# A change to a kernel

A Trainium2 kernel in Tile for eight cores. Each change is traced through the code before it is run; then its result is given, and at the end why.

## The inputs

From the reference program:

~~~python
kernel_name = 'mk_adj_ffn_d1_adj_r2_728968'
~~~

The reference program's inputs, by name, type and shape, before any split over the cores:

~~~text
x: bfloat16 [1354, 128]
adj: bfloat16 [1354, 1354]
L0_gnn_W1: bfloat16 [64, 128]
L0_gnn_W2: bfloat16 [64, 64]
L0_gnn_W3: bfloat16 [64, 128]
L0_gnn_U1: bfloat16 [2, 128, 128]
L0_gnn_U2: bfloat16 [2, 128, 128]
L0_gnn_ln_g: bfloat16 [128]
L0_gnn_ln_b: bfloat16 [128]
L0_ffn_Wr: bfloat16 [128, 64]
L0_ffn_br: bfloat16 [64]
L0_ffn_W1: bfloat16 [64, 128, 256]
L0_ffn_b1: bfloat16 [64, 256]
L0_ffn_W2: bfloat16 [64, 256, 128]
L0_ffn_b2: bfloat16 [64, 128]
~~~

## The kernel

This version passes the check below. Parts that the changes do not touch are left out, as marked.

~~~python
import math
from contextlib import ExitStack
from concourse import mybir
import concourse.bass as bass
BF = mybir.dt.bfloat16
F32 = mybir.dt.float32
F32R = mybir.dt.float32r
I32 = mybir.dt.int32
AL = mybir.AluOpType
AF = mybir.ActivationFunctionType
AX = mybir.AxisListType
N = 1354
R = 170
H = 85
NC_ = 16
D = 128
E = 64
CAP = 32
PW = 510
NIT = 11
KS = 40
NEG = -1e30
MAGIC = 12582912.0
T_LO = -math.log(10.0 * N) - 0.002
T_HI = 0.02
def input_shard_spec():
    return {}
def kernel(tc, ins, outs):
    nc = tc.nc
    out = outs[0]
    x = ins["x"]
    adj = ins["adj"]
    V = nc.vector
    S = nc.scalar
    G = nc.gpsimd
    PE = nc.tensor
    S.preload_act_table_set("natural_log_exp_and_others")
    pid = nc.sync.partition_id()
    with ExitStack() as es0:
        sb = es0.enter_context(tc.sbuf_pool(name="sb", bufs=1))
        ps = es0.enter_context(tc.psum_pool(name="ps", bufs=1))
        att_stack = ExitStack()
        at = att_stack.enter_context(tc.sbuf_pool(name="att", bufs=1))
        moe_pool = []
        def sbt(shape, dt, name):
            return sb.tile(shape, dt, name=name)
        def att(shape, dt, name):
            return at.tile(shape, dt, name=name)
        def moe(shape, dt, name):
            return moe_pool[0].tile(shape, dt, name=name)
        def psmall(shape, dt=F32):
            return ps.tile(shape, dt, name="psm", tag="psm", bufs=4)
        xall = att([H, NC_, D], BF, "xall")
        xown = sbt([H, 2, D], BF, "xown")
        adjo = att([H, 2, N], BF, "adjo")
        r0 = pid * R
        rlast = nc.s_assert_within(pid * R + 164 - (pid // 7) * 6, 0, N - 6)
        G.memset(xall[:, 15, :], 0.0)
        w1g = sbt([64, 128], BF, "w1g")
        w2g = sbt([64, 64], BF, "w2g")
        w3g = sbt([64, 128], BF, "w3g")
        nc.scalar.dma_start(out=xall[:, 0:8, :], in_=x[0:680, :].rearrange("(c p) d -> p c d", p=H))
        nc.sync.dma_start(out=xown[:, 0, :], in_=x[bass.ds(r0, H), :])
        nc.sync.dma_start(out=xown[0:79, 1, :], in_=x[bass.ds(r0 + H, 79), :])
        nc.sync.dma_start(out=xown[79:85, 1, :], in_=x[bass.ds(rlast, 6), :])
        nc.gpsimd.dma_start(out=xall[:, 8:15, :], in_=x[680:1275, :].rearrange("(c p) d -> p c d", p=H))
        nc.gpsimd.dma_start(out=xall[0:79, 15, :], in_=x[1275:N, :])
        nc.scalar.dma_start(out=w1g[:], in_=ins["L0_gnn_W1"][:, :])
        nc.scalar.dma_start(out=w2g[:], in_=ins["L0_gnn_W2"][:, :])
        nc.scalar.dma_start(out=w3g[:], in_=ins["L0_gnn_W3"][:, :])
        nc.sync.dma_start(out=adjo[:, 0, :], in_=adj[bass.ds(r0, H), :])
        nc.sync.dma_start(out=adjo[0:79, 1, :], in_=adj[bass.ds(r0 + H, 79), :])
        nc.sync.dma_start(out=adjo[79:85, 1, :], in_=adj[bass.ds(rlast, 6), :])
        u1 = sbt([128, 2, 128], BF, "u1")
        u2 = sbt([128, 2, 128], BF, "u2")
        nc.sync.dma_start(out=u1[:], in_=ins["L0_gnn_U1"].rearrange("n o d -> o n d"))
        nc.sync.dma_start(out=u2[:], in_=ins["L0_gnn_U2"].rearrange("n o d -> o n d"))
        lng = sbt([H, D], BF, "lng")
        lnb = sbt([H, D], BF, "lnb")
        nc.sync.dma_start(out=lng[:], in_=ins["L0_gnn_ln_g"][:].partition_broadcast(H))
        nc.sync.dma_start(out=lnb[:], in_=ins["L0_gnn_ln_b"][:].partition_broadcast(H))
        wr = sbt([D, E], BF, "wr")
        br = sbt([1, E], BF, "br")
        b1 = sbt([E, 256], BF, "b1")
        b2 = sbt([E, D], BF, "b2")
        nc.sync.dma_start(out=wr[:], in_=ins["L0_ffn_Wr"][:, :])
        nc.sync.dma_start(out=br[:], in_=ins["L0_ffn_br"].rearrange("(o e) -> o e", o=1))
        nc.sync.dma_start(out=b1[:], in_=ins["L0_ffn_b1"][:, :])
        nc.sync.dma_start(out=b2[:], in_=ins["L0_ffn_b2"][:, :])
        fw1 = sbt([D, E, 256], BF, "fw1")
        fw2 = sbt([D, E, 2, D], BF, "fw2")
        for q in range(4):
            es = slice(q * 16, (q + 1) * 16)
            nc.sync.dma_start(out=fw1[:, es, :], in_=ins["L0_ffn_W1"][es].rearrange("e d h -> d e h"))
        idf = sbt([128, 128], F32, "idf")
        idb = sbt([128, 128], BF, "idb")
        G.memset(idf[:], 0.0)
        G.affine_select(out=idf[:], in_=idf[:], compare_op=AL.not_equal, fill=1.0, base=0,
# ... lines 99 to 104 left out
        rowm = sbt([1, 126], BF, "rowm")
        colm = sbt([1, PW], BF, "colm")
# ... lines 107 to 121 left out
        for k in range(-2, 3):
            G.affine_select(out=bsum[:], in_=bsum[:], compare_op=AL.not_equal, fill=1.0, base=42 * k,
                            pattern=[[-1, 126]], channel_multiplier=1)
        G.tensor_scalar(hsum[:], bsum[:], 0.5, None, AL.mult)
        def ln_small(src3, nch, name):
            st = sb.tile([H, nch, 6], F32, name=name + "st")
            mv = sb.tile([H, nch, 2], F32, name=name + "mv")
            for c in range(nch):
                V.bn_stats(out=st[:, c, :], in_=src3[:, c, :])
            for c in range(nch):
                V.bn_aggr(out=mv[:, c, :], in_=st[:, c, :])
            rs = sb.tile([H, nch], F32, name=name + "rs")
            S.activation(rs[:], mv[:, :, 1], AF.Ln, bias=epsb[0:H, :])
            S.activation(rs[:], rs[:], AF.Exp, scale=-0.5)
            return mv, rs
        def ln_apply(dst, src3, mv, rs, nch):
            for c in range(nch):
                V.tensor_scalar(dst[:, c, :], src3[:, c, :], mv[:, c, 0:1], rs[:, c:c + 1], AL.subtract, AL.mult)
        def to_T(src3, name):
            pt = psmall([128, R])
            for h in range(2):
                PE.transpose(pt[:, h * H:(h + 1) * H], src3[:, h, :], idf[0:H, 0:H])
            t = sbt([128, R], F32R, name)
            V.tensor_copy(t[:], pt[:])
            return t
        def to_Tb(src3, name):
            pt = psmall([128, 2, H + 1], BF)
            for h in range(2):
                PE.transpose(pt[:, h, 0:H], src3[:, h, 0:128], idb[0:H, 0:H])
            t = sbt([128, R], BF, name)
            S.copy(t[:].rearrange("p (h i) -> p h i", h=2), pt[:, :, 0:H])
            return t
        Xo = sbt([H, 2, D], F32, "Xo")
        mvo, rso = ln_small(xown, 2, "lo")
        ln_apply(Xo, xown, mvo, rso, 2)
        Xn = att([H, NC_, D], F32, "Xn")
        XT = att([128, NC_ * H], F32R, "XT")
        for q in range(2):
            c0 = q * 8
            st = sbt([H, 8, 6], F32, f"st{q}")
            for c in range(8):
                V.bn_stats(out=st[:, c, :], in_=xall[:, c0 + c, :])
            mean = sbt([H, 8], F32, f"mean{q}")
            dm = sbt([H, 8], F32, f"dm{q}")
# ... lines 166 to 171 left out
            V.tensor_add(vv[:], vv[:], dm[:])
            S.activation(rs[:], vv[:], AF.Ln, bias=epsb[0:H, :], scale=1.0 / 128)
            S.activation(rs[:], rs[:], AF.Exp, scale=-0.5)
            V.tensor_add(mean[:], st[:, :, 1], st[:, :, 4])
            V.tensor_scalar(mean[:], mean[:], 0.5, None, AL.mult)
            V.scalar_tensor_tensor(nb[:], mean[:], -1.0, rs[:], AL.mult, AL.mult)
            for c in range(8):
                if c % 8 in (2, 5, 7):
                    S.activation(Xn[:, c0 + c, :], xall[:, c0 + c, :], AF.Identity, bias=nb[:, c:c + 1],
                                 scale=rs[:, c:c + 1])
                else:
                    V.tensor_scalar(Xn[:, c0 + c, :], xall[:, c0 + c, :], mean[:, c:c + 1], rs[:, c:c + 1],
                                    AL.subtract, AL.mult)
        w1f = att([64, 128], F32, "w1f")
        w2f = att([64, 64], F32, "w2f")
        w3f = att([64, 128], F32, "w3f")
        G.tensor_copy(w2f[:], w2g[:])
        G.tensor_copy(w3f[:], w3g[:])
        G.tensor_copy(w1f[:], w1g[:])
        pp = psmall([64, 128])
        PE.matmul(pp[:], lhsT=w2f[:], rhs=w3f[:], start=True, stop=True)
        pf = att([64, 128], F32, "pf")
        S.copy(pf[:], pp[:])
        pm = psmall([128, 128])
        PE.matmul(pm[:], lhsT=w1f[:], rhs=pf[:], start=True, stop=True)
        Mr = sbt([128, 128], F32R, "Mr")
        S.copy(Mr[:], pm[:])
        XoT = to_T(Xo, "XoT")
        for q in range(4):
            pt = psmall([128, 4 * H])
            for k in range(4):
                c = q * 4 + k
                PE.transpose(pt[:, k * H:(k + 1) * H], Xn[:, c, :], idf[0:H, 0:H])
            (S.copy if q % 2 else V.tensor_copy)(XT[:, q * 4 * H:(q + 1) * 4 * H], pt[:])
        AT = att([H, 18, R], BF, "AT")
        eA = att([128, N], F32, "eA")
        eB = att([126, PW], F32, "eB")
        uA = att([128, NC_ * H], BF, "uA")
        uB = att([126, PW], BF, "uB")
        jA = att([128, N], BF, "jA")
        jB = att([126, PW], BF, "jB")
        jC = att([126, PW], BF, "jC")
        totA = att([128, 1], F32, "totA")
        sBp = att([126, 1], F32, "sBp")
        G.memset(uA[:, N:], 0.0)
        QB = [att([128, 3, 126], F32R, f"QB{i}") for i in range(2)]
        for i in range(2):
            G.memset(QB[i][:].bitcast(F32), 0.0)
        def logits(step, QsrcT, XTall):
            pq = psmall([128, R])
            PE.matmul(pq[:], lhsT=Mr[:], rhs=QsrcT[:], start=True, stop=True)
            QT = att([128, 128], F32R, f"QT{step}")
            V.tensor_copy(QT[:], pq[:, 0:128])
            for p in range(3):
                S.copy(QB[step][:, p, p * 42:(p + 1) * 42], pq[:, 128:R])
            lA = ps.tile([128, 3, 512], F32, name="lA")
            lB = ps.tile([126, 512], F32, name="lB")
            for b in range(3):
                w = min(512, N - b * 512)
                PE.matmul(lA[:, b, 0:w], lhsT=QT[:], rhs=XTall[:, b * 512:b * 512 + w], start=True, stop=True)
            for p in range(3):
                w = min(PW, N - p * PW)
                PE.matmul(lB[:, 0:w], lhsT=QB[step][:, p, :], rhs=XTall[:, p * PW:p * PW + w],
                          start=(p == 0), stop=False)
            PE.matmul(lB[:, 0:PW], lhsT=rowm[:], rhs=colm[:], start=False, stop=True)
            return lA[:].rearrange("p a b -> p (a b)"), lB
        def dense(tag):
            def wt(shape, name, dt=F32):
                return att(shape, dt, tag + name)
            psB = psmall([126, 1])
            PE.matmul(psB[:], lhsT=bsum[:], rhs=sBp[:], start=True, stop=True)
            T = wt([128, 2], "T")
            V.memset(T[:], 1.0)
            V.tensor_scalar(T[:, 0:1], totA[:], 0.9, None, AL.mult)
            V.tensor_scalar(T[0:126, 1:2], psB[:], 0.9, None, AL.mult)
            tau = wt([128, 2], "tau")
            stB = wt([126, 2], "stB")
            FA = wt([128, NIT], "FA")
            rB = wt([126, NIT, 2], "rB")
            cA = wt([128, 1], "cA")
            cB = wt([126, 1], "cB")
            t0 = math.exp(0.5 * (T_LO + T_HI))
            V.memset(tau[:], t0)
            V.memset(stB[:, 0:1], 1.0 / t0)
            V.tensor_scalar(stB[:, 1:2], T[0:126, 1:2], 1.0 / t0, None, AL.mult)
            half = 0.5 * (T_HI - T_LO)
            for n in range(NIT):
                half *= 0.5
                r = math.exp(half)
                S.activation(jB[:], eB[:], AF.Relu, bias=neg1[0:126, :], scale=stB[:, 0:1],
                             accum_out=rB[:, n, 0:1])
                S.activation(jC[:], eB[:], AF.Sign, bias=neg1[0:126, :], scale=stB[:, 0:1],
                             accum_out=rB[:, n, 1:2])
                V.scalar_tensor_tensor(jA[:], eA[:], tau[:, 0:1], eA[:], AL.is_ge, AL.mult,
                                       accum_out=FA[:, n:n + 1])
                V.tensor_scalar(cA[:], FA[:, n:n + 1], T[:, 0:1], r - 1.0 / r, AL.is_ge, AL.mult)
                V.scalar_tensor_tensor(tau[:, 0:1], cA[:], 1.0 / r, tau[:, 0:1], AL.add, AL.mult)
                pF = psmall([126, 1])
                PE.matmul(pF[:], lhsT=ones1[:, 0:126], rhs=c765[:], start=True, stop=False)
                PE.matmul(pF[:], lhsT=bsum[:], rhs=rB[:, n, 0:1], start=False, stop=False)
                PE.matmul(pF[:], lhsT=hsum[:], rhs=rB[:, n, 1:2], start=False, stop=True)
                V.tensor_scalar(cB[:], pF[:], stB[:, 1:2], 1.0 / r - r, AL.is_ge, AL.mult)
                V.scalar_tensor_tensor(stB[:], cB[:].to_broadcast([126, 2]), r, stB[:], AL.add, AL.mult)
            rf = math.exp(half)
            V.reciprocal(tau[0:126, 1:2], stB[:, 0:1])
            lo = wt([128, 2], "lo_")
            hi = wt([128, 2], "hi_")
            V.tensor_scalar(lo[:], tau[:], 1.0 / rf, None, AL.mult)
            V.tensor_scalar(hi[:], tau[:], rf, None, AL.mult)
            hb = wt([126, 2], "hb")
            V.scalar_tensor_tensor(jB[:], eB[:], hi[0:126, 1:2], eB[:], AL.is_ge, AL.mult, accum_out=hb[:, 0:1])
            V.scalar_tensor_tensor(uB[:], eB[:], lo[0:126, 1:2], eB[:], AL.is_ge, AL.mult, accum_out=hb[:, 1:2])
            pF = psmall([126, 2])
            PE.matmul(pF[:], lhsT=bsum[:], rhs=hb[:], start=True, stop=True)
            HL = wt([128, 2, 2], "HL")
            tmp = wt([128, NIT], "tmp")
            tm2 = wt([128, NIT + 1], "tm2")
            V.memset(HL[:], 1.0)
            V.scalar_tensor_tensor(tmp[:], FA[:], T[:, 0:1], FA[:], AL.is_lt, AL.mult)
# ... lines 291 to 294 left out
            V.tensor_reduce(HL[:, 1, 0:1], tm2[:], axis=AX.X, op=AL.min)
            V.tensor_copy(HL[0:126, :, 1], pF[:])
            B = wt([128, 2], "B")
            m = wt([128, 2], "m")
            rt = wt([128, 2], "rt")
            f = wt([128, 2], "f")
            V.tensor_sub(B[:], HL[:, 1, :], HL[:, 0, :])
            V.tensor_scalar(B[:], B[:], 1e-30, None, AL.max)
            V.reciprocal(rt[:], tau[:])
            V.tensor_mul(m[:], B[:], rt[:])
            V.tensor_scalar(m[:], m[:], MAGIC, MAGIC, AL.add, AL.subtract)
            V.tensor_scalar(m[:], m[:], 1.0, None, AL.max)
            V.reciprocal(rt[:], B[:])
            V.tensor_sub(f[:], T[:], HL[:, 0, :])
            V.tensor_mul(f[:], f[:], rt[:])
            V.tensor_mul(f[:], f[:], m[:])
            V.tensor_scalar(f[:], f[:], 0.4999, None, AL.add)
            V.tensor_scalar(f[:], f[:], MAGIC, MAGIC, AL.add, AL.subtract)
            V.reciprocal(rt[:], m[:])
            V.tensor_mul(f[:], f[:], rt[:])
            V.tensor_scalar(f[:], f[:], 1.0, 0.0, AL.min, AL.max)
            V.tensor_scalar(jC[:], eB[:], hi[0:126, 1:2], f[0:126, 1:2], AL.is_ge, AL.max)
            V.tensor_mul(uB[:], uB[:], jC[:])
            for a, b in ((0, 8 * H), (8 * H, N)):
                V.scalar_tensor_tensor(uA[:, a:b], eA[:, a:b], lo[:, 0:1], eA[:, a:b], AL.is_ge, AL.mult)
                V.tensor_scalar(jA[:, a:b], eA[:, a:b], hi[:, 0:1], f[:, 0:1], AL.is_ge, AL.max)
                V.tensor_mul(uA[:, a:b], uA[:, a:b], jA[:, a:b])
        def a_times_v(vcol, dst):
            pB = psmall([H, 6, 128], BF)
            for c in range(6):
                PE.transpose(pB[:, c, 0:126], uB[:, c * H:(c + 1) * H], idb[0:126, 0:126])
            for p in range(3):
                (V.tensor_copy if p == 1 else S.copy)(AT[:, p * 6:(p + 1) * 6, 128:R],
                                                      pB[:, :, p * 42:(p + 1) * 42])
            for q in range(4):
                pA = psmall([H, 4, 128], BF)
                for k in range(4):
                    c = q * 4 + k
                    PE.transpose(pA[:, k, :], uA[:, c * H:(c + 1) * H], idb[:])
                (S.copy if q % 2 else V.tensor_copy)(AT[:, q * 4:(q + 1) * 4, 0:128], pA[:])
            for h in range(2):
                po = psmall([H, 132])
                for c in range(NC_):
                    PE.matmul(po[:, 0:129], lhsT=AT[:, c, h * H:(h + 1) * H], rhs=vcol(c),
                              start=(c == 0), stop=(c == NC_ - 1))
                rs = sb.tile([H, 1], F32, name=f"ars{h}")
                V.tensor_scalar(rs[:], po[:, 128:129], 1e-12, None, AL.max)
                V.reciprocal(rs[:], rs[:])
                if h:
                    V.tensor_scalar(dst[:, h, :], po[:, 0:128], rs[:], None, AL.mult)
                else:
                    S.mul(dst[:, h, :], po[:, 0:128], rs[:])
        lAf, lB = logits(0, XoT, XT)
        CA = att([128, 16, 8], F32, "CA")
        CB = att([126, 6, 8], F32, "CB")
        SL = att([128, 2, KS + 1], F32, "SL")
        ES = att([128, 2, KS + 1], F32, "ES")
        nm = att([128, 2], F32, "nm")
        nm3 = att([126, 1], F32, "nm3")
        V.memset(SL[:], 0.0)
        V.memset(ES[:], 1.0)
        for s in range(6):
            V.max(CB[:, s, :], lB[:, s * H:(s + 1) * H])
        pcb = psmall([42, 3, 48])
        for p in range(3):
# ... lines 360 to 367 left out
        V.max(SL[:, 0, 0:8], cA_)
        V.tensor_scalar(nm[:, 0:1], SL[:, 0, 0:1], -1.0, None, AL.mult)
        S.activation(eA[:], lAf[:, 0:N], AF.Exp, bias=nm[:, 0:1], accum_out=totA[:])
        V.max(SL[0:42, 1, 0:8], pcf)
        V.tensor_scalar(nm[0:42, 1:2], SL[0:42, 1, 0:1], -1.0, None, AL.mult)
# ... lines 373 to 403 left out
        for k in range(2):
            V.tensor_scalar(nk[:, k, :], cs[:, k, :], T1[:, k:k + 1], 1e30, AL.is_ge, AL.mult)
        V.tensor_add(mn[:], nk[:], ES[:, :, 0:KS])
        V.tensor_reduce(lo1[:], mn[:], axis=AX.X, op=AL.min)
        V.tensor_scalar(lo1[:], lo1[:], 1.0 - 2e-6, None, AL.mult)
        plo = psmall([126, 1])
        PE.matmul(plo[:], lhsT=bsum[0:42, :], rhs=lo1[0:42, 1:2], start=True, stop=True)
        lo3 = att([126, 1], F32, "lo3")
        V.tensor_copy(lo3[:], plo[:])
        V.scalar_tensor_tensor(uB[:], eB[:], lo3[:], eB[:], AL.is_ge, AL.mult)
        V.tensor_tensor(mk[:, :, 0:KS], nk[:], ES[:, :, 0:KS], AL.min)
        V.tensor_copy(mk[:, :, KS:], ES[:, :, KS - 1:KS + 1])
        V.tensor_reduce(m3[:], mk[:], axis=AX.X, op=AL.max)
        V.tensor_tensor(fl[:], m3[:], lo1[:], AL.is_ge)
        pfl = psmall([1, 1])
        PE.matmul(pfl[:], lhsT=fl[:, 0:1], rhs=onec[:], start=True, stop=False)
        PE.matmul(pfl[:], lhsT=fl[0:42, 1:2], rhs=onec[0:42, :], start=False, stop=True)
        fli = att([1, 1], I32, "fli")
        S.copy(fli[:], pfl[:])
        for a, b in ((0, 8 * H), (8 * H, N)):
            V.scalar_tensor_tensor(uA[:, a:b], eA[:, a:b], lo1[:, 0:1], eA[:, a:b], AL.is_ge, AL.mult)
        V1 = att([H, NC_, 132], BF, "V1")
        G.memset(V1[:, :, 128:132], 1.0)
        G.tensor_copy(V1[:, :, 0:128], Xn[:])
        Vo = att([H, 2, 132], BF, "Vo")
        G.memset(Vo[:, :, 128:132], 1.0)
        G.tensor_copy(Vo[:, :, 0:128], Xo[:])
        pay = att([128, 2, 2, 132], BF, "pay")
        G.memset(pay[:], 1.0)
        adjT = att([H, NC_, R], BF, "adjT")
        G.memset(adjT[:, 15, :], 0.0)
        for q in range(4):
            for h in range(2):
                pt = psmall([H, 4, H + 1], BF)
                for k in range(4):
                    c = q * 4 + k
                    w = H if c < 15 else 79
                    PE.transpose(pt[0:w, k, 0:H], adjo[:, h, c * H:c * H + w], idb[0:H, 0:H])
                if q < 3:
                    S.copy(adjT[:, q * 4:q * 4 + 4, h * H:(h + 1) * H], pt[:, :, 0:H])
                else:
                    S.copy(adjT[:, 12:15, h * H:(h + 1) * H], pt[:, 0:3, 0:H])
                    S.copy(adjT[0:79, 15, h * H:(h + 1) * H], pt[0:79, 3, 0:H])
        rrow = sbt([H, 2], F32, "rrow")
        def rstep(vcol, Vown, dst, first):
            for h in range(2):
                pr = psmall([H, 132])
                for c in range(NC_):
                    PE.matmul(pr[:, 0:129], lhsT=adjT[:, c, h * H:(h + 1) * H], rhs=vcol(c),
                              start=(c == 0), stop=False)
                PE.matmul(pr[:, 0:129], lhsT=idb[0:H, 0:H], rhs=Vown[:, h, 0:129], start=False, stop=True)
                if first:
                    V.reciprocal(rrow[:, h:h + 1], pr[:, 128:129])
                S.mul(dst[:, h, 0:128], pr[:, 0:128], rrow[:, h:h + 1])
        Xf1 = pay[0:H, 0, :, :]
        rstep(lambda c: V1[:, c, 0:129], Vo, Xf1, True)
        nov = nc.values_load(fli[:], min_val=0, max_val=170)
        with tc.If(nov > 0):
            dense("d1")
        Xa1 = sbt([H, 2, D], F32, "Xa1")
        a_times_v(lambda c: V1[:, c, 0:129], Xa1)
        XaT = to_T(Xa1, "XaT")
        G.tensor_copy(pay[0:H, 1, :, 0:128], Xa1[:])
        everyT = att([128, 8, R], F32R, "everyT")
        everyP = att([128, 8, 2, 2, 132], BF, "everyP")
        grp = [list(range(8))]
        with tc.collective(replica_groups=grp, shared_outs=[everyT[:], everyP[:]], sems=2) as cc:
            s0, s1 = cc.sems
            n0 = cc.remote_dma_broadcast_einops(everyT[:], XaT[:], remote_sem=s0, repeat="R p f -> S p R f")
            n1 = cc.remote_dma_broadcast_einops(
                everyP[:].rearrange("p r a b c -> p r (a b c)"), pay[:].rearrange("p a b c -> p (a b c)"),
                remote_sem=s1, repeat="R p f -> S p R f")
            cc.wait_inc(s0, n0, acquire=[everyT[:]])
            cc.wait_inc(s1, n1, acquire=[everyP[:]])
        G.tensor_copy(fw2[0:1, :, :, 0:1].rearrange("p e k o -> p (e k o)"), everyP[0:1, 0, 0, 0, 0:128])
        for q in range(4):
            es = slice(q * 16, (q + 1) * 16)
            for k in range(2):
                nc.sync.dma_start(out=fw2[:, es, k, :],
                                  in_=ins["L0_ffn_W2"][es, k * 128:(k + 1) * 128, :].rearrange("e h o -> h e o"))
        lAf, lB = logits(1, XaT, everyT[:].rearrange("p r f -> p (r f)"))
        mB = att([126, 1], F32, "mB")
        V.reduce_max(mB[:], lB[:, 0:PW], axis=AX.X)
        pmx = psmall([42, 3])
        for p in range(3):
# ... lines 489 to 491 left out
        V.reduce_max(nm2[0:42, 1:2], pmx[:], axis=AX.X, negate=True)
        S.activation(eA[:], lAf[:, 0:N], AF.Exp, bias=nm2[:, 0:1], accum_out=totA[:])
        pnm = psmall([126, 1])
        PE.matmul(pnm[:], lhsT=bsum[0:42, :], rhs=nm2[0:42, 1:2], start=True, stop=True)
        V.tensor_copy(nm3[:], pnm[:])
        S.activation(eB[:], lB[:, 0:PW], AF.Exp, bias=nm3[:], accum_out=sBp[:])
        dense("d2")
        Xf2 = sbt([H, 2, D], BF, "Xf2")
        rstep(lambda c: everyP[0:H, c // 2, 0, c % 2, 0:129], Xf1, Xf2, False)
        UT = sbt([128, 4, 128], BF, "UT")
        pu = psmall([128, 4, 128], BF)
        for i, (u, n) in enumerate(((u1, 0), (u2, 0), (u1, 1), (u2, 1))):
            PE.transpose(pu[:, i, :], u[:, n, :], idb[:])
        S.copy(UT[:], pu[:])
        Xf1T = to_Tb(Xf1, "Xf1T")
        Xa1T = sbt([128, R], BF, "Xa1T")
        G.tensor_copy(Xa1T[:], XaT[:].bitcast(F32))
        Xf2T = to_Tb(Xf2, "Xf2T")
        xb = sbt([H, 2, D], F32, "xb")
        for h in range(2):
            G.tensor_tensor(xb[:, h, :], xown[:, h, :], lnb[:], AL.add)
        tri = sbt([H, H], BF, "tri")
        G.memset(tri[:], 1.0)
        G.affine_select(out=tri[:], in_=tri[:], compare_op=AL.is_gt, fill=0.0, base=0,
# ... lines 516 to 523 left out
        G.affine_select(out=ind[:], in_=ind[:], compare_op=AL.not_equal, fill=1.0, base=0,
                        pattern=[[-1, E], [0, CAP]], channel_multiplier=1)
# ... lines 526 to 529 left out
        wrf = sbt([D, E], F32, "wrf")
        G.tensor_copy(wrf[:], wr[:])
        brf = sbt([1, E], F32, "brf")
        G.tensor_copy(brf[:], br[:])
        Xa2 = sbt([H, 2, D], BF, "Xa2")
        a_times_v(lambda c: everyP[0:H, c // 2, 1, c % 2, 0:129], Xa2)
        Xa2T = to_Tb(Xa2, "Xa2T")
        hh = sbt([H, 2, D], F32, "hh")
        for h in range(2):
            pz = psmall([H, D])
            for i, t in enumerate((Xf1T, Xa1T, Xf2T, Xa2T)):
                PE.matmul(pz[:], lhsT=t[:, h * H:(h + 1) * H], rhs=UT[:, i, :],
                          start=(i == 0), stop=(i == 3))
            V.tensor_add(hh[:, h, :], pz[:], Xo[:, h, :])
        mvh, rsh = ln_small(hh, 2, "lh")
        ln_apply(hh, hh, mvh, rsh, 2)
        x1 = sbt([H, 2, D], F32, "x1")
        V.tensor_tensor(hh[:], hh[:], lng[:].rearrange("p (o d) -> p o d", o=1).to_broadcast([H, 2, D]), AL.mult)
        V.tensor_add(x1[:], xb[:], hh[:])
        att_stack.close()
        moe_pool.append(es0.enter_context(tc.sbuf_pool(name="moe", bufs=1, reuse_waits="tile")))
        y = sbt([H, 2, D], F32, "y")
        mvy, rsy = ln_small(x1, 2, "ly")
        ln_apply(y, x1, mvy, rsy, 2)
        pt = psmall([128, R])
        for h in range(2):
            PE.transpose(pt[:, h * H:(h + 1) * H], y[:, h, :], idf[0:H, 0:H])
        yT = sbt([128, R], F32, "yT")
        V.tensor_copy(yT[:], pt[:])
        yb = sbt([H, 2, D], BF, "yb")
        S.copy(yb[:], y[:])
        pl = psmall([H, 2, E])
        for h in range(2):
            PE.matmul(pl[:, h, :], lhsT=yT[:, h * H:(h + 1) * H], rhs=wrf[:], start=True, stop=False)
            PE.matmul(pl[:, h, :], lhsT=ones1[:, 0:H], rhs=brf[:], start=False, stop=True)
        m8 = sbt([H, 2, 8], F32, "m8")
# ... lines 566 to 575 left out
        pr = psmall([H, 2, E])
# ... lines 577 to 580 left out
        P = moe([H, 2, CAP, E], BF, "P")
# ... lines 582 to 611 left out
        Y = moe([128, 16, D], BF, "Y")
        GT = moe([128, 18, R], BF, "GT")
# ... lines 614 to 660 left out
        with tc.If(nov2 > 0):
# ... lines 662 to 667 left out
            for k in range(2):
                pb = psmall([128, E], BF)
                PE.transpose(pb[:], b1[:, k * 128:(k + 1) * 128], idb[0:E, 0:E])
                V.tensor_copy(b1f[:, k, :], pb[:])
            ht = moe([128, 2, R], BF, "ht")
            for e in range(E):
                for k in range(2):
                    ph = psmall([128, R])
                    PE.matmul(ph[:], lhsT=fw1[:, e, k * 128:(k + 1) * 128], rhs=yTb[:], start=True, stop=True)
                    S.activation(ht[:, k, :], ph[:], AF.Relu, bias=b1f[:, k, e:e + 1])
                for h in range(2):
                    po = psmall([H, D])
                    for k in range(2):
                        PE.matmul(po[:], lhsT=ht[:, k, h * H:(h + 1) * H], rhs=fw2[:, e, k, :],
                                  start=(k == 0), stop=(k == 1))
                    V.scalar_tensor_tensor(acc[:, h, :], po[:], gov[:, h, e:e + 1], acc[:, h, :], AL.mult, AL.add)
            V.tensor_copy(fin[0:H, :, :], acc[:])
        everyO = sbt([128, 8, 2 * D], BF, "everyO")
        with tc.collective(replica_groups=grp, shared_outs=[everyO[:]], sems=1) as cc:
            (s0,) = cc.sems
            n0 = cc.remote_dma_broadcast_einops(everyO[:], fin[:].rearrange("p h d -> p (h d)"), remote_sem=s0,
                                                repeat="R p f -> S p R f")
            cc.wait_inc(s0, n0, acquire=[everyO[:]])
        eo = everyO[:].rearrange("p r (h d) -> p (r h) d", h=2)
        nc.sync.dma_start(out=out[0:1275, :].rearrange("(c p) d -> p c d", p=H), in_=eo[0:H, 0:15, :])
        nc.scalar.dma_start(out=out[1275:N, :], in_=eo[0:79, 15, :])
~~~

## The check

Each version is built for the chip and then run in the instruction-level simulator with its race detector on. The run must end, and the outputs must be finite and agree with the reference within bounds. A version can fail by a data race, a semaphore race, a deadlock, NaN or inf, wrong values, a read of memory that it has not written, or a refusal by the build. The simulator fills memory that was never written with NaN and refuses most reads of bytes that still belong to an earlier tile. Tile gives a tile its slot at its first write; tiles of one tag take their slots in the order in which the code first writes them, while other ready work may be reordered; a deadlock over slots is found when the kernel is built.

## Change 1, to the kernel above

~~~diff
--- before.py
+++ after.py
@@ -34,7 +34,6 @@
     S = nc.scalar
     G = nc.gpsimd
     PE = nc.tensor
-    S.preload_act_table_set("natural_log_exp_and_others")
     pid = nc.sync.partition_id()
     with ExitStack() as es0:
         sb = es0.enter_context(tc.sbuf_pool(name="sb", bufs=1))
@@ -49,28 +48,31 @@
         def moe(shape, dt, name):
             return moe_pool[0].tile(shape, dt, name=name)
         def psmall(shape, dt=F32):
-            return ps.tile(shape, dt, name="psm", tag="psm", bufs=4)
+            return ps.tile(shape, dt, name="psm", tag="psm", bufs=3)
+        def pback(shape, dt=F32):
+            return ps.tile(shape, dt, name="pbk", tag="pbk", bufs=1)
         xall = att([H, NC_, D], BF, "xall")
         xown = sbt([H, 2, D], BF, "xown")
         adjo = att([H, 2, N], BF, "adjo")
         r0 = pid * R
         rlast = nc.s_assert_within(pid * R + 164 - (pid // 7) * 6, 0, N - 6)
-        G.memset(xall[:, 15, :], 0.0)
         w1g = sbt([64, 128], BF, "w1g")
         w2g = sbt([64, 64], BF, "w2g")
         w3g = sbt([64, 128], BF, "w3g")
-        nc.scalar.dma_start(out=xall[:, 0:8, :], in_=x[0:680, :].rearrange("(c p) d -> p c d", p=H))
-        nc.sync.dma_start(out=xown[:, 0, :], in_=x[bass.ds(r0, H), :])
-        nc.sync.dma_start(out=xown[0:79, 1, :], in_=x[bass.ds(r0 + H, 79), :])
-        nc.sync.dma_start(out=xown[79:85, 1, :], in_=x[bass.ds(rlast, 6), :])
-        nc.gpsimd.dma_start(out=xall[:, 8:15, :], in_=x[680:1275, :].rearrange("(c p) d -> p c d", p=H))
-        nc.gpsimd.dma_start(out=xall[0:79, 15, :], in_=x[1275:N, :])
-        nc.scalar.dma_start(out=w1g[:], in_=ins["L0_gnn_W1"][:, :])
+        V.memset(xall[:, 14:16, :], 0.0)
+        nc.scalar.dma_start(out=xall[:, 0:8, :].rearrange("p (r h) d -> p r h d", h=2),
+                            in_=x[0:4 * R, :].rearrange("(r p h) d -> p r h d", p=H, h=2))
+        nc.sync.dma_start(out=xall[:, 8:14, :].rearrange("p (r h) d -> p r h d", h=2),
+                          in_=x[4 * R:7 * R, :].rearrange("(r p h) d -> p r h d", p=H, h=2))
+        nc.sync.dma_start(out=xall[0:82, 14:16, :], in_=x[7 * R:N, :].rearrange("(p h) d -> p h d", h=2))
         nc.scalar.dma_start(out=w2g[:], in_=ins["L0_gnn_W2"][:, :])
         nc.scalar.dma_start(out=w3g[:], in_=ins["L0_gnn_W3"][:, :])
-        nc.sync.dma_start(out=adjo[:, 0, :], in_=adj[bass.ds(r0, H), :])
-        nc.sync.dma_start(out=adjo[0:79, 1, :], in_=adj[bass.ds(r0 + H, 79), :])
-        nc.sync.dma_start(out=adjo[79:85, 1, :], in_=adj[bass.ds(rlast, 6), :])
+        nc.scalar.dma_start(out=w1g[:], in_=ins["L0_gnn_W1"][:, :])
+        S.preload_act_table_set("natural_log_exp_and_others")
+        nc.sync.dma_start(out=xown[0:82, :, :], in_=x[bass.ds(r0, 164), :].rearrange("(p h) d -> p h d", h=2))
+        nc.sync.dma_start(out=xown[82:85, :, :], in_=x[bass.ds(rlast, 6), :].rearrange("(p h) d -> p h d", h=2))
+        nc.sync.dma_start(out=adjo[0:82, :, :], in_=adj[bass.ds(r0, 164), :].rearrange("(p h) d -> p h d", h=2))
+        nc.sync.dma_start(out=adjo[82:85, :, :], in_=adj[bass.ds(rlast, 6), :].rearrange("(p h) d -> p h d", h=2))
         u1 = sbt([128, 2, 128], BF, "u1")
         u2 = sbt([128, 2, 128], BF, "u2")
         nc.sync.dma_start(out=u1[:], in_=ins["L0_gnn_U1"].rearrange("n o d -> o n d"))
@@ -142,15 +144,25 @@
             for h in range(2):
                 PE.transpose(pt[:, h * H:(h + 1) * H], src3[:, h, :], idf[0:H, 0:H])
             t = sbt([128, R], F32R, name)
-            V.tensor_copy(t[:], pt[:])
+            V.tensor_copy(t[:].rearrange("d (p h) -> d h p", h=2), pt[:].rearrange("d (h p) -> d h p", h=2))
             return t
-        def to_Tb(src3, name):
-            pt = psmall([128, 2, H + 1], BF)
+        def to_Tb(src3, name, alloc):
+            pt = alloc([128, 2, H + 1], BF)
             for h in range(2):
                 PE.transpose(pt[:, h, 0:H], src3[:, h, 0:128], idb[0:H, 0:H])
             t = sbt([128, R], BF, name)
             S.copy(t[:].rearrange("p (h i) -> p h i", h=2), pt[:, :, 0:H])
             return t
+        w1f = att([64, 128], F32, "w1f")
+        G.tensor_copy(w1f[:], w1g[:])
+        pp = psmall([64, 128])
+        PE.matmul(pp[:], lhsT=w2g[:], rhs=w3g[:], start=True, stop=True)
+        pf = att([64, 128], F32, "pf")
+        S.copy(pf[:], pp[:])
+        pm = psmall([128, 128])
+        PE.matmul(pm[:], lhsT=w1f[:], rhs=pf[:], start=True, stop=True)
+        Mr = sbt([128, 128], F32R, "Mr")
+        S.copy(Mr[:], pm[:])
         Xo = sbt([H, 2, D], F32, "Xo")
         mvo, rso = ln_small(xown, 2, "lo")
         ln_apply(Xo, xown, mvo, rso, 2)
@@ -182,27 +194,15 @@
                 else:
                     V.tensor_scalar(Xn[:, c0 + c, :], xall[:, c0 + c, :], mean[:, c:c + 1], rs[:, c:c + 1],
                                     AL.subtract, AL.mult)
-        w1f = att([64, 128], F32, "w1f")
-        w2f = att([64, 64], F32, "w2f")
-        w3f = att([64, 128], F32, "w3f")
-        G.tensor_copy(w2f[:], w2g[:])
-        G.tensor_copy(w3f[:], w3g[:])
-        G.tensor_copy(w1f[:], w1g[:])
-        pp = psmall([64, 128])
-        PE.matmul(pp[:], lhsT=w2f[:], rhs=w3f[:], start=True, stop=True)
-        pf = att([64, 128], F32, "pf")
-        S.copy(pf[:], pp[:])
-        pm = psmall([128, 128])
-        PE.matmul(pm[:], lhsT=w1f[:], rhs=pf[:], start=True, stop=True)
-        Mr = sbt([128, 128], F32R, "Mr")
-        S.copy(Mr[:], pm[:])
         XoT = to_T(Xo, "XoT")
         for q in range(4):
             pt = psmall([128, 4 * H])
             for k in range(4):
                 c = q * 4 + k
                 PE.transpose(pt[:, k * H:(k + 1) * H], Xn[:, c, :], idf[0:H, 0:H])
-            (S.copy if q % 2 else V.tensor_copy)(XT[:, q * 4 * H:(q + 1) * 4 * H], pt[:])
+            (S.copy if q % 2 else V.tensor_copy)(
+                XT[:, q * 4 * H:(q + 1) * 4 * H].rearrange("d (r p h) -> d r h p", r=2, h=2),
+                pt[:].rearrange("d (r h p) -> d r h p", r=2, h=2))
         AT = att([H, 18, R], BF, "AT")
         eA = att([128, N], F32, "eA")
         eB = att([126, PW], F32, "eB")
@@ -218,22 +218,22 @@
         for i in range(2):
             G.memset(QB[i][:].bitcast(F32), 0.0)
         def logits(step, QsrcT, XTall):
+            lA = ps.tile([128, 3, 512], F32, name="lA")
+            lB = ps.tile([126, 512], F32, name="lB")
+            PE.matmul(lB[:, 0:PW], lhsT=rowm[:], rhs=colm[:], start=True, stop=False)
             pq = psmall([128, R])
             PE.matmul(pq[:], lhsT=Mr[:], rhs=QsrcT[:], start=True, stop=True)
             QT = att([128, 128], F32R, f"QT{step}")
             V.tensor_copy(QT[:], pq[:, 0:128])
             for p in range(3):
                 S.copy(QB[step][:, p, p * 42:(p + 1) * 42], pq[:, 128:R])
-            lA = ps.tile([128, 3, 512], F32, name="lA")
-            lB = ps.tile([126, 512], F32, name="lB")
             for b in range(3):
                 w = min(512, N - b * 512)
                 PE.matmul(lA[:, b, 0:w], lhsT=QT[:], rhs=XTall[:, b * 512:b * 512 + w], start=True, stop=True)
             for p in range(3):
                 w = min(PW, N - p * PW)
                 PE.matmul(lB[:, 0:w], lhsT=QB[step][:, p, :], rhs=XTall[:, p * PW:p * PW + w],
-                          start=(p == 0), stop=False)
-            PE.matmul(lB[:, 0:PW], lhsT=rowm[:], rhs=colm[:], start=False, stop=True)
+                          start=False, stop=(p == 2))
             return lA[:].rearrange("p a b -> p (a b)"), lB
         def dense(tag):
             def wt(shape, name, dt=F32):
@@ -250,6 +250,7 @@
             rB = wt([126, NIT, 2], "rB")
             cA = wt([128, 1], "cA")
             cB = wt([126, 1], "cB")
+            qB = wt([126, 1], "qB")
             t0 = math.exp(0.5 * (T_LO + T_HI))
             V.memset(tau[:], t0)
             V.memset(stB[:, 0:1], 1.0 / t0)
@@ -270,8 +271,9 @@
                 PE.matmul(pF[:], lhsT=ones1[:, 0:126], rhs=c765[:], start=True, stop=False)
                 PE.matmul(pF[:], lhsT=bsum[:], rhs=rB[:, n, 0:1], start=False, stop=False)
                 PE.matmul(pF[:], lhsT=hsum[:], rhs=rB[:, n, 1:2], start=False, stop=True)
-                V.tensor_scalar(cB[:], pF[:], stB[:, 1:2], 1.0 / r - r, AL.is_ge, AL.mult)
-                V.scalar_tensor_tensor(stB[:], cB[:].to_broadcast([126, 2]), r, stB[:], AL.add, AL.mult)
+                G.tensor_scalar(cB[:], pF[:], stB[:, 1:2], 1.0 / r - r, AL.is_ge, AL.mult)
+                G.tensor_scalar(qB[:], cB[:], r, None, AL.add)
+                G.tensor_scalar(stB[:], stB[:], qB[:], None, AL.mult)
             rf = math.exp(half)
             V.reciprocal(tau[0:126, 1:2], stB[:, 0:1])
             lo = wt([128, 2], "lo_")
@@ -322,7 +324,7 @@
         def a_times_v(vcol, dst):
             pB = psmall([H, 6, 128], BF)
             for c in range(6):
-                PE.transpose(pB[:, c, 0:126], uB[:, c * H:(c + 1) * H], idb[0:126, 0:126])
+                PE.transpose(pB[:, c, 0:126], uB[:, c // 2 * R + c % 2:(c // 2 + 1) * R:2], idb[0:126, 0:126])
             for p in range(3):
                 (V.tensor_copy if p == 1 else S.copy)(AT[:, p * 6:(p + 1) * 6, 128:R],
                                                       pB[:, :, p * 42:(p + 1) * 42])
@@ -330,12 +332,12 @@
                 pA = psmall([H, 4, 128], BF)
                 for k in range(4):
                     c = q * 4 + k
-                    PE.transpose(pA[:, k, :], uA[:, c * H:(c + 1) * H], idb[:])
+                    PE.transpose(pA[:, k, :], uA[:, c // 2 * R + c % 2:(c // 2 + 1) * R:2], idb[:])
                 (S.copy if q % 2 else V.tensor_copy)(AT[:, q * 4:(q + 1) * 4, 0:128], pA[:])
             for h in range(2):
                 po = psmall([H, 132])
                 for c in range(NC_):
-                    PE.matmul(po[:, 0:129], lhsT=AT[:, c, h * H:(h + 1) * H], rhs=vcol(c),
+                    PE.matmul(po[:, 0:129], lhsT=AT[:, c, h::2], rhs=vcol(c),
                               start=(c == 0), stop=(c == NC_ - 1))
                 rs = sb.tile([H, 1], F32, name=f"ars{h}")
                 V.tensor_scalar(rs[:], po[:, 128:129], 1e-12, None, AL.max)
@@ -345,6 +347,41 @@
                 else:
                     S.mul(dst[:, h, :], po[:, 0:128], rs[:])
         lAf, lB = logits(0, XoT, XT)
+        V1 = att([H, NC_, 132], BF, "V1")
+        G.memset(V1[:, :, 128:132], 1.0)
+        G.tensor_copy(V1[:, :, 0:128], Xn[:])
+        Vo = att([H, 2, 132], BF, "Vo")
+        G.memset(Vo[:, :, 128:132], 1.0)
+        G.tensor_copy(Vo[:, :, 0:128], Xo[:])
+        pay = att([128, 2, 2, 132], BF, "pay")
+        G.memset(pay[:], 1.0)
+        adjT = att([H, NC_, R], BF, "adjT")
+        G.memset(adjT[:, 14:16, :], 0.0)
+        for q in range(4):
+            for h in range(2):
+                pt = pback([H, 4, H + 1], BF)
+                for k in range(4):
+                    c = q * 4 + k
+                    w = H if c < 14 else 82
+                    PE.transpose(pt[0:w, k, 0:H], adjo[:, h, c // 2 * R + c % 2:c // 2 * R + 2 * w:2], idb[0:H, 0:H])
+                if q < 3:
+                    (S.copy if h else V.tensor_copy)(adjT[:, q * 4:q * 4 + 4, h * H:(h + 1) * H], pt[:, :, 0:H])
+                else:
+                    S.copy(adjT[:, 12:14, h * H:(h + 1) * H], pt[:, 0:2, 0:H])
+                    S.copy(adjT[0:82, 14:16, h * H:(h + 1) * H], pt[0:82, 2:4, 0:H])
+        rrow = sbt([H, 2], F32, "rrow")
+        def rstep(vcol, Vown, dst, first):
+            for h in range(2):
+                pr = pback([H, 132])
+                for c in range(NC_):
+                    PE.matmul(pr[:, 0:129], lhsT=adjT[:, c, h * H:(h + 1) * H], rhs=vcol(c),
+                              start=(c == 0), stop=False)
+                PE.matmul(pr[:, 0:129], lhsT=idb[0:H, 0:H], rhs=Vown[:, h, 0:129], start=False, stop=True)
+                if first:
+                    V.reciprocal(rrow[:, h:h + 1], pr[:, 128:129])
+                S.mul(dst[:, h, 0:128], pr[:, 0:128], rrow[:, h:h + 1])
+        Xf1 = pay[0:H, 0, :, :]
+        rstep(lambda c: V1[:, c, 0:129], Vo, Xf1, True)
         CA = att([128, 16, 8], F32, "CA")
         CB = att([126, 6, 8], F32, "CB")
         SL = att([128, 2, KS + 1], F32, "SL")
@@ -422,41 +459,6 @@
         S.copy(fli[:], pfl[:])
         for a, b in ((0, 8 * H), (8 * H, N)):
             V.scalar_tensor_tensor(uA[:, a:b], eA[:, a:b], lo1[:, 0:1], eA[:, a:b], AL.is_ge, AL.mult)
-        V1 = att([H, NC_, 132], BF, "V1")
-        G.memset(V1[:, :, 128:132], 1.0)
-        G.tensor_copy(V1[:, :, 0:128], Xn[:])
-        Vo = att([H, 2, 132], BF, "Vo")
-        G.memset(Vo[:, :, 128:132], 1.0)
-        G.tensor_copy(Vo[:, :, 0:128], Xo[:])
-        pay = att([128, 2, 2, 132], BF, "pay")
-        G.memset(pay[:], 1.0)
-        adjT = att([H, NC_, R], BF, "adjT")
-        G.memset(adjT[:, 15, :], 0.0)
-        for q in range(4):
-            for h in range(2):
-                pt = psmall([H, 4, H + 1], BF)
-                for k in range(4):
-                    c = q * 4 + k
-                    w = H if c < 15 else 79
-                    PE.transpose(pt[0:w, k, 0:H], adjo[:, h, c * H:c * H + w], idb[0:H, 0:H])
-                if q < 3:
-                    S.copy(adjT[:, q * 4:q * 4 + 4, h * H:(h + 1) * H], pt[:, :, 0:H])
-                else:
-                    S.copy(adjT[:, 12:15, h * H:(h + 1) * H], pt[:, 0:3, 0:H])
-                    S.copy(adjT[0:79, 15, h * H:(h + 1) * H], pt[0:79, 3, 0:H])
-        rrow = sbt([H, 2], F32, "rrow")
-        def rstep(vcol, Vown, dst, first):
-            for h in range(2):
-                pr = psmall([H, 132])
-                for c in range(NC_):
-                    PE.matmul(pr[:, 0:129], lhsT=adjT[:, c, h * H:(h + 1) * H], rhs=vcol(c),
-                              start=(c == 0), stop=False)
-                PE.matmul(pr[:, 0:129], lhsT=idb[0:H, 0:H], rhs=Vown[:, h, 0:129], start=False, stop=True)
-                if first:
-                    V.reciprocal(rrow[:, h:h + 1], pr[:, 128:129])
-                S.mul(dst[:, h, 0:128], pr[:, 0:128], rrow[:, h:h + 1])
-        Xf1 = pay[0:H, 0, :, :]
-        rstep(lambda c: V1[:, c, 0:129], Vo, Xf1, True)
         nov = nc.values_load(fli[:], min_val=0, max_val=170)
         with tc.If(nov > 0):
             dense("d1")
@@ -499,14 +501,14 @@
         Xf2 = sbt([H, 2, D], BF, "Xf2")
         rstep(lambda c: everyP[0:H, c // 2, 0, c % 2, 0:129], Xf1, Xf2, False)
         UT = sbt([128, 4, 128], BF, "UT")
-        pu = psmall([128, 4, 128], BF)
+        pu = pback([128, 4, 128], BF)
         for i, (u, n) in enumerate(((u1, 0), (u2, 0), (u1, 1), (u2, 1))):
             PE.transpose(pu[:, i, :], u[:, n, :], idb[:])
         S.copy(UT[:], pu[:])
-        Xf1T = to_Tb(Xf1, "Xf1T")
+        Xf1T = to_Tb(Xf1, "Xf1T", pback)
         Xa1T = sbt([128, R], BF, "Xa1T")
         G.tensor_copy(Xa1T[:], XaT[:].bitcast(F32))
-        Xf2T = to_Tb(Xf2, "Xf2T")
+        Xf2T = to_Tb(Xf2, "Xf2T", pback)
         xb = sbt([H, 2, D], F32, "xb")
         for h in range(2):
             G.tensor_tensor(xb[:, h, :], xown[:, h, :], lnb[:], AL.add)
@@ -533,12 +535,12 @@
         G.tensor_copy(brf[:], br[:])
         Xa2 = sbt([H, 2, D], BF, "Xa2")
         a_times_v(lambda c: everyP[0:H, c // 2, 1, c % 2, 0:129], Xa2)
-        Xa2T = to_Tb(Xa2, "Xa2T")
+        Xa2T = to_Tb(Xa2, "Xa2T", psmall)
         hh = sbt([H, 2, D], F32, "hh")
         for h in range(2):
             pz = psmall([H, D])
             for i, t in enumerate((Xf1T, Xa1T, Xf2T, Xa2T)):
-                PE.matmul(pz[:], lhsT=t[:, h * H:(h + 1) * H], rhs=UT[:, i, :],
+                PE.matmul(pz[:], lhsT=(t[:, h::2] if i == 1 else t[:, h * H:(h + 1) * H]), rhs=UT[:, i, :],
                           start=(i == 0), stop=(i == 3))
             V.tensor_add(hh[:, h, :], pz[:], Xo[:, h, :])
         mvh, rsh = ln_small(hh, 2, "lh")
@@ -688,6 +690,5 @@
             n0 = cc.remote_dma_broadcast_einops(everyO[:], fin[:].rearrange("p h d -> p (h d)"), remote_sem=s0,
                                                 repeat="R p f -> S p R f")
             cc.wait_inc(s0, n0, acquire=[everyO[:]])
-        eo = everyO[:].rearrange("p r (h d) -> p (r h) d", h=2)
-        nc.sync.dma_start(out=out[0:1275, :].rearrange("(c p) d -> p c d", p=H), in_=eo[0:H, 0:15, :])
-        nc.scalar.dma_start(out=out[1275:N, :], in_=eo[0:79, 15, :])
+        nc.sync.dma_start(out=out[0:7 * R, :].rearrange("(r p h) d -> p r (h d)", p=H, h=2), in_=everyO[0:H, 0:7, :])
+        nc.scalar.dma_start(out=out[7 * R:N, :].rearrange("(p h) d -> p (h d)", h=2), in_=everyO[0:82, 7, :])
~~~

### Trace

1. The diff, hunk by hunk.
 - `S.preload_act_table_set` moves after the first ScalarE DMA issues.
 - `psm` drops from 4 to 3 buffers; a new PSUM tag `pbk` has 1.
 - `xall`, `xown`, `adjo` load rows as (r p h); the zero fill of `xall` becomes chunks 14:16.
 - `to_T` and the `XT` copies permute columns; `to_Tb` takes an allocator.
 - The `Mr` chain moves up and reads bf16 `w2g`, `w3g`; `w2f`, `w3f` go.
 - `logits` starts `lB` with the `rowm`/`colm` matmul.
 - `dense` adds `qB` and moves the `stB` update from `V` to `G`.
 - `a_times_v` takes step-2 columns of `uA`, `uB`, `AT`.
 - `V1`, `Vo`, `pay`, `adjT`, `rstep` move up to after `logits(0)`, on `pback`.
 - The `pz` matmul takes `t[:, h::2]` for `Xa1T`; the output DMAs use the (r p h) layout.

2. Do the PSUM banks still fit? `lA` is 3×512 fp32, 3 banks; `lB` is 1; `psm` 3; `pbk` 1. The sum is 8, the chip's count. The largest `psm` tile printed is `[128, 4 * H]` fp32, 340×4 = 1360 bytes, and `pback([128, 4, 128], BF)` is 1024 bytes, so each stays in one bank.

3. Can the single `pbk` slot cycle? First trip, q=0 h=0: four transposes fill `pt`, then `V.tensor_copy` into `adjT` empties it. At q=3, two `S.copy` calls empty it before the next trip. In `rstep`, `pr` is filled by 17 matmuls, read by the reciprocal and `S.mul`, and no second `pbk` tile is written between. `pu`, then the two `to_Tb` tiles, each end in an `S.copy`. No holder waits for a later `pbk` tile. Among the printed `psm` users, `psB` is read by `T`, each `pF` of the loop by its update, the last `pF` by the copy into `HL`, and at most one is still needed when the next is first written.

4. Input coverage. `xall[:, 8:14]` takes rows 680 to 1189, 510 = 3·85·2. `xall[0:82, 14:16]` takes 1190 to 1353, 164 = 82·2. The memset of chunks 14:16 is written first in code, on overlapping bytes, and Tile tracks write after write. For pid 0, `rlast` = 164, so `xown[82:85]` gets rows 164 to 169. For pid 7, 1190+164−6 = 1348, the last six rows, in bounds. `ds(r0, 164)` ends at 1354 there, equal to N.

5. Are columns still matched? In `XT` the copy puts `pt` order (r h p) at r·170+2p+h. That is the natural row number, since chunk c = 2r+h holds row r·170+2p+h at partition p. `XoT` is put in the same order by `"d (p h) -> d h p"`. So `uA` partitions and `AT` columns 0:170 are the core's rows in natural order, and `AT[:, c, h::2]` picks 85 rows of parity h, which is how `Xo[:, h, :]` is laid out.

6. Slice ends. `uA` for c=0 is 0:170:2, 85 columns; c=7 is 511:680:2, 85; c=15 is 1191:1360:2, 85, within the 1360 of `uA`, whose tail from N is zeroed. `uB` at c=5 is 341:510:2, 85. `adjo` at c=14 is 1190:1354:2, 82; at c=15 it is 1191:1354:2, 82; the tile has 1354 columns. `adjT` rows 82 to 84 of chunks 14 and 15 are zeroed by `G.memset(adjT[:, 14:16, :], 0.0)`.

7. The `Xa1T` mix. `Xa1T` copies `XaT`, in natural order, so `t[:, h::2]` at i == 1 is right. `Xf1T`, `Xf2T`, `Xa2T` come from `to_Tb`, still (h p), and take `h * H:(h + 1) * H`. The row orders agree in all four. The output writes `everyO[0:H, 0:7, :]` to (r p h) rows and 82 partitions of rank 7 to 164 rows, again consistent, as far as `fin` (its fill partly left out) keeps the token layout.

8. `lB` accumulation. Does the new order lose a group? The `rowm` matmul with `start=True` covers 0:510 of the bank and 126 partitions, four quadrants. The three QB matmuls follow with `start=False`, widths 510, 510, 334, and add. The PSUM page of the Trainium skill says bits are set per written column, so the sums hold. `lB` has its own bank, so no other group clears it.

9. `Mr` chain: `lhsT=w2g[:], rhs=w3g[:]` are both bf16 into fp32 PSUM, legal; `w1f` is written by `G.tensor_copy` before its matmul, and `w1g` by a DMA printed above. `pf` is written by ScalarE, which may read PSUM.

10. The moved `V1`, `Vo`, `pay` block: `Xn` and `Xo` are written before `logits(0)`; `rstep` uses `idb` (setup partly left out, in setup lines before it). `G.tensor_copy(V1...)` reads SBUF only. Its `S.mul` writes `Xf1`, a view of `pay`, after `G.memset(pay[:], 1.0)` in code order.

11. Now the `stB` update in `dense`. Which engine reads what? `pF = psmall([126, 1])`, and `psmall` takes its tile from `ps`, opened with `tc.psum_pool`. Three matmuls write it: `c765` with start, `bsum`, `hsum` with stop. The next line is `G.tensor_scalar(cB[:], pF[:], stB[:, 1:2], 1.0 / r - r, AL.is_ge, AL.mult)`, and `G = nc.gpsimd`. So input 0 of a GpSimd instruction is a PSUM operand. The engine is named explicitly, not `nc.any`, so nothing reroutes it.
 The Trainium skill's page on PSUM states that GpSimd has no PSUM read or write port, and that any GpSimd op with a PSUM operand fails the back end's verifier. The instruction is emitted for n = 0, for a middle n = 5 and for n = 10, in both `dense("d1")` and `dense("d2")`. The `tc.If(nov > 0)` around the first does not matter to a build, and `d2` is unconditional.

12. The two following lines are legal by themselves: `G.tensor_scalar(qB[:], cB[:], r, None, AL.add)` and the multiply of `stB` by the `[126,1]` `qB` stay in SBUF. The arithmetic is unchanged: (cB + r)·stB. Step 11 stands without them.

13. Other `G` lines of the diff, checked for the same: `w1f`, `V1`, `Vo`, `pay`, `adjT` and `QB` all touch SBUF tiles. Only `pF` is in PSUM.

14. Weighing. The layout change, the bank count and the `lB` group all close on printed lines. The one fault is certain on every schedule: `pF[:]` as an operand of `G.tensor_scalar`, met while the kernel is built, before any simulated value exists. The forecast is a refusal by the build.

Verdict before the run: the build refuses it (chance of passing: 3 in 100).

### Result

The version was refused by the build.

~~~text
ValueError: I-601 (InstTensorScalarPtr): ins[0], tensor 'psm_597', is in PSUM, which the Pool engine (nc.gpsimd) cannot read or write, and the compiler refuses it. Issue this instruction on nc.vector or nc.scalar, or give it a tensor in SBUF
~~~

## Trying a fix

Step 11 found this fault: the message's ins[0], `psm_597`, is the `psmall` tile `pF` read by `G.tensor_scalar(cB[:], pF[:], ...)`. That compare needs an engine with a PSUM port; VectorE serves, and the SBUF-only `qB` and `stB` updates stay on `G`.

~~~diff
--- before.py
+++ after.py
@@ -272,5 +272,5 @@
                 PE.matmul(pF[:], lhsT=bsum[:], rhs=rB[:, n, 0:1], start=False, stop=False)
                 PE.matmul(pF[:], lhsT=hsum[:], rhs=rB[:, n, 1:2], start=False, stop=True)
-                G.tensor_scalar(cB[:], pF[:], stB[:, 1:2], 1.0 / r - r, AL.is_ge, AL.mult)
+                V.tensor_scalar(cB[:], pF[:], stB[:, 1:2], 1.0 / r - r, AL.is_ge, AL.mult)
                 G.tensor_scalar(qB[:], cB[:], r, None, AL.add)
                 G.tensor_scalar(stB[:], stB[:], qB[:], None, AL.mult)
~~~

VectorE reads `pF` and writes `cB` in SBUF, so no printed `G` line keeps a PSUM operand. The patch adds no tile and keeps the arithmetic; Tile orders the V to G handover through `cB`. What remains is what the refusal hid: three `psm` slots against left-out users, the single `pbk` slot, and left-out lines that might assume the old row order. The printed layout closes, so a pass is likely. Chance of passing: 85 in 100.

The patched version passed the check.

The run confirms that the `pF` operand caused the refusal and that the patched version passes the simulator; it was not run on a chip. The patch cures the fault: VectorE may read PSUM. It gives up one line of the move, the compare, while `qB` and `stB` stay on `G`. ScalarE could instead copy `pF` to SBUF for the `G` compare. The layout, slot and `lB` hunks were not tested alone.

## Why change 1 failed

The rule that decides is in the message and on the PSUM page of the Trainium skill: GpSimd can neither read nor write PSUM. Before the change, both lines of the `stB` update ran on `V`, and VectorE has a PSUM read port, so `pF` was a legal operand there. The engine is named, so nothing reroutes the instruction.

On a chip. The build refuses this version, so no program exists and nothing reaches a chip.

The trace in hindsight. The forecast was right, by the right cause. Step 11 decided it. Step 2 is wrong in one claim: the largest printed `psm` tile is not `[128, 4 * H]` but `pB = psmall([H, 6, 128], BF)` in `a_times_v`, 6×128×2 = 1536 bytes; that also fits one 2 KiB bank, so the step's conclusion stands. Other recounts agree: 3+1+3+1 = 8 banks; 340×4 = 1360 bytes; 510 and 164 rows; 85 columns at 0:170:2 and 1191:1360:2; 82 at 1190:1354:2. The patched version passes with the layout, bank and `lB` changes in place, which supports the conclusions of steps 2 to 10 for the simulator, though no run tested those hunks alone. Steps 7 and 10 leaned on partly left-out lines (`fin`, `idb`), and said so. Step 14 therefore overstates when it says that the layout change closes on printed lines: the path from the tokens to `fin` is partly left out, and only the passing run covers it.

To carry over. When a change puts an instruction on `nc.gpsimd`, trace each operand to its pool: a tile from a PSUM pool cannot be a GpSimd operand.
